# A change to a kernel

A Trainium2 kernel in Tile for eight cores. Each change is traced through the code before it is run; then its result is given, and at the end why.

## The inputs

From the reference program:

~~~python
kernel_name = 'mk_conv_preact_d2_conv_nchw256_7c378b'
~~~

The reference program's inputs, by name, type and shape, before any split over the cores:

~~~text
x: bfloat16 [2, 256, 64, 64]
L0_conv_gamma: bfloat16 [256]
L0_conv_beta: bfloat16 [256]
L0_conv_W_in: bfloat16 [1024, 256]
L0_conv_conv_w: bfloat16 [512, 1, 4]
L0_conv_conv_b: bfloat16 [512]
L0_conv_W_xp: bfloat16 [48, 512]
L0_conv_W_dt: bfloat16 [512, 16]
L0_conv_b_dt: bfloat16 [512]
L0_conv_A_log: bfloat16 [512, 16]
L0_conv_D: bfloat16 [512]
L0_conv_W_out: bfloat16 [256, 512]
L0_conv_W1: bfloat16 [1024, 256]
L0_conv_b1: bfloat16 [1024]
L0_conv_W2: bfloat16 [256, 1024]
L0_conv_b2: bfloat16 [256]
L1_conv_qkv_w: bfloat16 [768, 256]
L1_conv_qkv_b: bfloat16 [768]
~~~

## The kernel

This version passes the check below. Parts that the changes do not touch are left out, as marked.

~~~python
from concourse import mybir
import concourse.bass as bass
F32 = mybir.dt.float32
BF = mybir.dt.bfloat16
ALU = mybir.AluOpType
AF = mybir.ActivationFunctionType
AX = mybir.AxisListType
G8 = [list(range(8))]
SC = 32 ** -0.5
ENGS = (mybir.EngineType.PE, mybir.EngineType.Activation, mybir.EngineType.DVE)
ET = mybir.EngineType
THR = (50.0 * 32 ** 0.5) ** 2
LNEXP = "natural_log_exp_and_others"
def input_shard_spec():
    return {"L0_conv_A_log": (("core_a", "core_b", "hbm"), None)}
def kernel(tc, ins, outs):
    nc = tc.nc
    out = outs[0]
    x = ins["x"].rearrange("b c h w -> b c (h w)")
    W = {k[8:]: v for k, v in ins.items() if k != "x"}
    psp = nc.sync.partition_id()
    pdve = nc.vector.partition_id()
    from contextlib import ExitStack
    es = ExitStack()
    with es:
        cp = es.enter_context(tc.sbuf_pool(name="const", bufs=1))
        wk = es.enter_context(tc.sbuf_pool(name="work", bufs=1))
        dp = es.enter_context(tc.tile_pool(name="dram", bufs=2, space=bass.MemoryType.DRAM))
        misc = es.enter_context(tc.psum_pool(name="misc", bufs=2))
        yps = es.enter_context(tc.psum_pool(name="yps", bufs=1))
        sps = es.enter_context(tc.psum_pool(name="sps", bufs=2))
        pvp = es.enter_context(tc.psum_pool(name="pvp", bufs=1))
        def mp():
            return misc.tile([128, 512], F32, name="mp", tag="mp")
        def bc(ap, shape):
            return ap.to_broadcast(shape)
        xs = [cp.tile([128, 2, 4, 131], BF, name=f"xs{b}") for b in range(2)]
        with nc.allow_non_contiguous_dma(reason="small"):
            def xload(b):
                xb = x[b].rearrange("(ct p) t -> p ct t", p=128)
                nc.sync.dma_start(out=xs[b][:, :, 0, 3:131], in_=xb[:, :, bass.ds(psp * 128, 128)])
                nc.sync.dma_start(out=xs[b][:, :, 0, 0:3], in_=xb[:, :, bass.ds((psp * 128 + 4093) % 4096, 3)])
                for s in range(1, 4):
                    nc.sync.dma_start(out=xs[b][:, :, s, :], in_=xb[:, :, bass.ds(psp * 128 + (1024 * s - 3), 131)])
            xload(0)
            win_n = wk.tile([128, 4, 256], BF, name="win_n", tag="dtb", bufs=4)
            nc.scalar.dma_start(out=win_n[:], in_=W["W_in"][0:512].rearrange("(p b) c -> p b c", b=4))
            cw_n = cp.tile([128, 4, 4], BF, name="cw_n")
            nc.scalar.dma_start(out=cw_n[:], in_=W["conv_w"].rearrange("(p b) o k -> p b (o k)", b=4))
            wz_n = wk.tile([128, 4, 256], BF, name="wz_n", tag="dtb", bufs=4)
            nc.scalar.dma_start(out=wz_n[:], in_=W["W_in"][512:1024].rearrange("(p b) c -> p b c", b=4))
            wxp_n = wk.tile([48, 512], BF, name="wxp_n", tag="xy")
            nc.scalar.dma_start(out=wxp_n[:], in_=W["W_xp"][:, :])
            xload(1)
            wdt_n = cp.tile([128, 4, 16], BF, name="wdt_n")
            nc.sync.dma_start(out=wdt_n[:], in_=W["W_dt"].rearrange("(p b) r -> p b r", b=4))
            al16 = wk.tile([16, 8, 8], BF, name="al16", tag="y2", bufs=2)
            nc.sync.dma_start(out=al16[:], in_=W["A_log"].rearrange("(a b) (h n) -> a (b h) n", b=4, n=8))
            vecs = cp.tile([128, 3, 4], BF, name="vecs")
            for j, nm in enumerate(("conv_b", "b_dt", "D")):
                nc.sync.dma_start(out=vecs[:, j, :], in_=W[nm].rearrange("(p b) -> p b", b=4))
            gb = cp.tile([128, 3, 2], BF, name="gb")
            for j, nm in enumerate(("gamma", "beta", "b2")):
                nc.sync.dma_start(out=gb[:, j, :], in_=W[nm].rearrange("(ct p) -> p ct", p=128))
            wo_n = cp.tile([128, 2, 512], BF, name="wo_n", tag="qr0")
            w12_n = cp.tile([128, 2, 2048], BF, name="w12_n", tag="kr0")
            w1_n = w12_n[:, 0].rearrange("p (m c) -> p m c", c=256)
            w2_n = w12_n[:, 1].rearrange("p (k h) -> p k h", k=2)
            b1row = cp.tile([1, 1024], BF, name="b1row")
            nc.sync.dma_start(out=b1row[:], in_=W["b1"].rearrange("(o h) -> o h", o=1))
            wq_n = cp.tile([96, 256], BF, name="wq_n")
            nc.sync.dma_start(out=wq_n[:], in_=W["qkv_w"].rearrange("(z h) c -> z h c", z=3)[:, bass.ds(psp * 32, 32), :])
            bq_n = cp.tile([1, 3, 32], BF, name="bq_n")
            nc.sync.dma_start(out=bq_n[:], in_=W["qkv_b"].rearrange("(o z h) -> o z h", o=1, z=3)[:, :, bass.ds(psp * 32, 32)])
        ident = cp.tile([128, 128], BF, name="ident")
        nc.gpsimd.memset(ident[:], 1.0)
        nc.gpsimd.affine_select(out=ident[:], in_=ident[:], compare_op=ALU.is_equal, fill=0.0, base=0, pattern=[[-1, 128]], channel_multiplier=1)
        ones256 = cp.tile([128, 128], BF, name="ones256")
        nc.gpsimd.memset(ones256[:], 1.0 / 256.0)
        eps = cp.tile([128, 1], F32, name="eps")
        nc.gpsimd.memset(eps[:], 1e-5)
        gmat = cp.tile([128, 16, 8], F32, name="gmat")
# ... lines 83 to 85 left out
        mk = cp.tile([128, 8], F32, name="mk")
        nc.gpsimd.memset(mk[:], 1.0)
        nc.gpsimd.memset(mk[:, 0:1], 0.0)
        onerow = cp.tile([1, 128], BF, name="onerow")
        nc.gpsimd.memset(onerow[:], 1.0)
        hsel = cp.tile([128, 2], BF, name="hsel")
# ... lines 92 to 94 left out
        m16 = cp.tile([128, 8], F32, name="m16")
# ... lines 96 to 98 left out
        rep16 = cp.tile([16, 8, 16], BF, name="rep16")
        nc.gpsimd.tensor_copy(rep16[:], ident[0:16, 0:16].unsqueeze(1).to_broadcast([16, 8, 16]))
        sel2 = cp.tile([128, 2], F32, name="sel2")
# ... lines 102 to 104 left out
        sel = cp.tile([128, 4, 64], BF, name="sel")
        nc.gpsimd.memset(sel[:], 0.0)
        i2 = wk.tile([128, 2, 256], BF, name="i2", tag="hid")
        nc.gpsimd.memset(i2[:], 0.0)
        for ct in range(2):
            nc.gpsimd.tensor_copy(i2[:, ct, 128 * ct:128 * ct + 128], ident[:])
        brow = cp.tile([1, 3, 128], BF, name="brow")
# ... lines 112 to 114 left out
        wqt = cp.tile([128, 2, 3, 128], BF, name="wqt")
# ... lines 116 to 118 left out
        cwf = cp.tile([128, 16], F32, name="cwf")
        nc.vector.tensor_copy(cwf[:], cw_n[:].rearrange("p b k -> p (b k)"))
        diag = wk.tile([128, 16, 128], BF, name="diag", tag="h", bufs=3)
        for j in range(16):
            nc.vector.tensor_scalar(diag[:, j, :], ident[:], cwf[:, j:j + 1], None, ALU.mult)
        st = cp.tile([128, 4, 2], F32, name="st")
        stf = cp.tile([128, 4, 2], F32, name="stf")
        sta = wk.tile([128, 8, 8], F32, name="sta", tag="ym")
        for b in range(2):
            for ct in range(2):
                b6 = wk.tile([128, 6], F32, name="b6", tag="b6", bufs=4)
# ... lines 130 to 133 left out
        nc.vector.tensor_add(stf[:, :, 1], stf[:, :, 1], st[:, :, 1])
        with tc.collective(replica_groups=G8, shared_outs=[sta[:]], sems=1) as cc:
            inc = cc.remote_dma_broadcast_einops(sta[:], stf[:].rearrange("p a b -> p (a b)"), remote_sem=cc.sems[0], repeat="R p f -> S p R f")
            cc.wait_inc(cc.sems[0], inc, acquire=[sta[:]])
        seln = cp.tile([128, 16], F32, name="seln")
        nc.vector.tensor_reduce(seln[:], ident[:].rearrange("p (n a) -> p a n", a=16), axis=AX.X, op=ALU.add)
        wtap = cp.tile([128, 2, 4, 512], BF, name="wtap", tag="wtap")
        wzT = cp.tile([128, 2, 4, 128], BF, name="wzT")
        wxT = cp.tile([128, 4, 48], BF, name="wxT")
        wBC = cp.tile([128, 4, 32, 16], BF, name="wBC")
        wdT = cp.tile([16, 4, 128], BF, name="wdT")
        for b4 in range(4):
            ps = sps.tile([128, 1024], F32, name="sp", tag="sp")
# ... lines 147 to 150 left out
        for b4 in range(4):
            nc.gpsimd.tensor_copy(sel[:, b4, 16 * b4:16 * b4 + 16], seln[:])
        vf = cp.tile([128, 3, 4], F32, name="vf")
        nc.vector.tensor_copy(vf[:], vecs[:])
        gbf = cp.tile([128, 3, 2], F32, name="gbf")
        nc.vector.tensor_copy(gbf[:], gb[:])
        def gn(avg, k, nm):
            v = cp.tile([128, k], F32, name=nm + "v")
            r = cp.tile([128, k], F32, name=nm + "r")
            nmr = cp.tile([128, k], F32, name=nm + "n")
            m = avg[:, :, 0]
            nc.vector.tensor_mul(v[:], m, m)
            nc.vector.tensor_sub(v[:], avg[:, :, 1], v[:])
            nc.scalar.activation(v[:], v[:], AF.Ln, bias=eps[:])
            nc.scalar.activation(r[:], v[:], AF.Exp, scale=-0.5)
            nc.vector.scalar_tensor_tensor(nmr[:], m, -1.0, r[:], ALU.mult, ALU.mult)
            return r, nmr
        sred = cp.tile([128, 8], F32, name="sred")
        nc.vector.tensor_reduce(sred[:], sta[:].rearrange("p r f -> p f r"), axis=AX.X, op=ALU.add)
        ps = mp()
        nc.tensor.matmul(ps[:, 0:8], gmat[:].rearrange("p g e -> p (g e)"), sred[:], start=True, stop=True)
        avg1 = cp.tile([128, 4, 2], F32, name="avg1")
        nc.vector.tensor_scalar(avg1[:].rearrange("p a b -> p (a b)"), ps[:, 0:8], 0.125, None, ALU.mult)
        r1, nmr1 = gn(avg1, 4, "g1")
        def w_rest():
            ps = mp()
            psv = ps[:, 0:192].rearrange("p (b o) -> p b o", b=4)
            wxv = wxp_n[:].rearrange("o (p b) -> o b p", b=4)
            for b4 in range(4):
                nc.tensor.matmul(psv[:, b4, :], wxv[:, b4, :], ident[0:48, 0:48], start=True, stop=True)
            nc.scalar.copy(wxT[:], psv)
            nc.gpsimd.tensor_copy(wBC[:], wxT[:, :, 16:48].unsqueeze(3).to_broadcast([128, 4, 32, 16]))
            ps = mp()
            for b4 in range(4):
                nc.tensor.matmul(ps[0:16, b4 * 128:b4 * 128 + 128], wdt_n[:, b4, :], ident[:], start=True, stop=True)
            nc.scalar.copy(wdT[:].rearrange("r b p -> r (b p)"), ps[0:16, :])
        def w_z():
            for ct in range(2):
                ps = mp()
                for b4 in range(4):
                    nc.tensor.matmul(ps[:, b4 * 128:b4 * 128 + 128], wz_n[:, b4, ct * 128:ct * 128 + 128], ident[:], start=True, stop=True)
                nc.scalar.copy(wzT[:, ct].rearrange("p b q -> p (b q)"), ps[:])
        st_b = [dict() for _ in range(2)]
        def ln_a(b):
# ... lines 195 to 197 left out
            xg = wk.tile([128, 2, 524], BF, name="xg", tag="da", bufs=4)
            sq = wk.tile([128, 2, 524], BF, name="sq", tag="da", bufs=4)
            for ct in range(2):
                xf = xs[b][:, ct].rearrange("p s i -> p (s i)")
                k = 2 * b + ct
                nc.vector.tensor_scalar(xg[:, ct, :], xf, r1[:, k:k + 1], nmr1[:, k:k + 1], ALU.mult, ALU.add)
                nc.scalar.activation(sq[:, ct, :], xf, AF.Square, bias=nmr1[:, k:k + 1], scale=r1[:, k:k + 1])
            d["xg"], d["sq"] = xg, sq
            d["yn"] = cp.tile([128, 2, 4, 131], BF, name=f"yn{b}", tag="yn0" if b == 0 else "vt1")
        def ln_m(b, h):
            d = st_b[b]
            xg, sq = d["xg"], d["sq"]
            sl = slice(262 * h, 262 * h + 262)
            pp = sps.tile([128, 1024], F32, name="sp", tag="sp")
            pm, pe = pp[:, 0:262], pp[:, 512:774]
            for ct in range(2):
                nc.tensor.matmul(pm, ones256[:], xg[:, ct, sl], start=ct == 0, stop=ct == 1)
            for ct in range(2):
                nc.tensor.matmul(pe, ones256[:], sq[:, ct, sl], start=ct == 0, stop=ct == 1)
            d["lm", h] = pm, pe
        def ln_b(b, h):
# ... lines 219 to 222 left out
            va = wk.tile([128, 262], F32, name="va", tag="pe", bufs=4)
            rs = wk.tile([128, 262], F32, name="rs", tag="pe", bufs=4)
            xc = wk.tile([128, 2, 262], F32, name="xc", tag="h", bufs=3)
# ... lines 226 to 228 left out
            nc.vector.tensor_sub(va[:], pe, va[:])
            nc.scalar.activation(va[:], va[:], AF.Ln, bias=eps[:])
            nc.scalar.activation(rs[:], va[:], AF.Exp, scale=-0.5)
            d["ln", h] = xc, rs
        def ln_c(b, h):
            d = st_b[b]
            xc, rs = d["ln", h]
            sl = slice(262 * h, 262 * h + 262)
            yn = d["yn"]
            ynf = yn[:].rearrange("p c s i -> p c (s i)")
            nc.vector.tensor_mul(xc[:], xc[:], rs[:].unsqueeze(1).to_broadcast([128, 2, 262]))
            for ct in range(2):
                nc.vector.tensor_scalar(ynf[:, ct, sl], xc[:, ct], gbf[:, 0, ct:ct + 1], gbf[:, 1, ct:ct + 1], ALU.mult, ALU.add)
            if h == 0:
                nc.vector.tensor_scalar(yn[:, :, 0, 0:3], yn[:, :, 0, 0:3], mk[:, bass.ds(pdve, 1)], None, ALU.mult)
        def uz(b):
            d = st_b[b]
            if b == 0:
                d["u"] = cp.tile([128, 4, 4, 128], BF, name="u0")[:]
                d["sz"] = cp.tile([128, 4, 4, 128], BF, name="sz0")[:]
            else:
                t = cp.tile([128, 2, 4, 4, 128], BF, name="uz1", tag="kr1")
                d["u"], d["sz"] = t[:, 0], t[:, 1]
        def conv(b, pr, s0=0, n_s=4):
            d = st_b[b]
            yn, u = d["yn"], d["u"]
            w = 128 * n_s
            ps = sps.tile([128, 1024], F32, name="sp", tag="sp")
            for b2 in range(2):
                b4 = 2 * pr + b2
                pv = ps[:, 512 * b2:512 * b2 + w].rearrange("p (s i) -> p s i", s=n_s)
                n = 0
                for ct in range(2):
                    for k in range(4):
                        nc.tensor.matmul(pv, wtap[:, ct, b4, k * 128:k * 128 + 128], yn[:, ct, s0:s0 + n_s, k:k + 128], start=n == 0, stop=n == 7)
                        n += 1
            for b2 in range(2):
                b4 = 2 * pr + b2
                pv = ps[:, 512 * b2:512 * b2 + w].rearrange("p (s i) -> p s i", s=n_s)
                nc.scalar.activation(u[:, b4, s0:s0 + n_s], pv, AF.Silu, bias=vf[:, 0, b4:b4 + 1])
        def zgate(b, pr):
            d = st_b[b]
            yn, sz = d["yn"], d["sz"]
            ps = sps.tile([128, 1024], F32, name="sp", tag="sp")
            for b2 in range(2):
                b4 = 2 * pr + b2
                pv = ps[:, 512 * b2:512 * b2 + 512].rearrange("p (s i) -> p s i", s=4)
                for ct in range(2):
                    nc.tensor.matmul(pv, wzT[:, ct, b4, :], yn[:, ct, :, 3:131], start=ct == 0, stop=ct == 1)
            nc.scalar.activation(sz[:, 2 * pr:2 * pr + 2].rearrange("p b s i -> p (b s i)"), ps[:], AF.Silu)
        def pre_alloc(b):
            d = st_b[b]
            d["dd"] = wk.tile([128, 4, 8, 128], BF, name="dd", tag="dd")
            d["bct"] = wk.tile([128, 4, 4, 128], BF, name="bct", tag="bct")
            d["carry"] = cp.tile([128, 4, 2], BF, name=f"carry{b}")
        def xproj(b, s0=0, n_s=4):
            d = st_b[b]
            u, w = d["u"], 128 * n_s
            ps = mp()
            for b4 in range(4):
                nc.tensor.matmul(ps[0:16, 0:w], wxT[:, b4, 0:16], u[:, b4, s0:s0 + n_s].rearrange("p s i -> p (s i)"), start=b4 == 0, stop=b4 == 3)
            pdt = wk.tile([16, 512], BF, name="pdt", tag="t1")
            nc.vector.tensor_copy(pdt[:, 0:w], ps[0:16, 0:w])
            d["pdt"] = pdt
        def dtg(b, pr, s0=0, n_s=4):
            d = st_b[b]
            dd, pdt, u, w = d["dd"], d["pdt"], d["u"], 128 * n_s
            for b2 in range(2):
                b4 = 2 * pr + b2
                pv = mp()[:, 0:w]
                nc.tensor.matmul(pv, wdT[:, b4, :], pdt[:, 0:w], start=True, stop=True)
                nc.scalar.activation(dd[:, s0:s0 + n_s, 2 * b4, :], pv.rearrange("p (s i) -> p s i", s=n_s), AF.Softplus, bias=vf[:, 1, b4:b4 + 1])
        def dtm(b, s0=0, n_s=4):
            d = st_b[b]
            dd, u = d["dd"], d["u"]
            for b4 in range(4):
                nc.vector.tensor_mul(dd[:, s0:s0 + n_s, 2 * b4 + 1, :], dd[:, s0:s0 + n_s, 2 * b4, :], u[:, b4, s0:s0 + n_s])
        def bcg(b, j, eng, s0=0, n_s=4):
            d = st_b[b]
            u, bct, w = d["u"], d["bct"], 128 * n_s
            ps = mp()
            for b4 in range(4):
                nc.tensor.matmul(ps[:, 0:w], wBC[:, b4, 8 * j:8 * j + 8, :].rearrange("p n a -> p (n a)"), u[:, b4, s0:s0 + n_s].rearrange("p s i -> p (s i)"), start=b4 == 0, stop=b4 == 3)
            pv = ps[:, 0:w].rearrange("p (s i) -> p s i", s=n_s)
            if eng == "v":
                nc.vector.tensor_copy(bct[:, s0:s0 + n_s, j, :], pv)
            else:
                nc.scalar.copy(bct[:, s0:s0 + n_s, j, :], pv)
        def finish_pre(b):
            d = st_b[b]
            for b4 in range(4):
                nc.vector.tensor_scalar(d["u"][:, b4], d["u"][:, b4], vf[:, 2, b4:b4 + 1], None, ALU.mult)
            d["xa"] = cp.tile([128, 4, 8, 132], F32, name=f"xa{b}", tag="xa")
        def exch(b, s):
            d = st_b[b]
            dtx = dp.tile([16, 8, 8, 128], BF, name="dtx", tag="dtx", bufs=2)
            bcr = wk.tile([128, 8, 4, 128], BF, name="bcr", tag="bcr", bufs=2)
            with tc.collective(replica_groups=G8, shared_outs=[dtx[:], bcr[:]], sems=2, stream=f"b{b}") as cc:
                i2_ = cc.remote_dma_broadcast_einops(bcr[:], d["bct"][:, s].rearrange("p c i -> p (c i)"), remote_sem=cc.sems[1], repeat="R p f -> S p R f", strict_dest=False)
                cc.wait_inc(cc.sems[1], i2_, acquire=[bcr[:]])
                i1 = cc.remote_dma_broadcast_einops(dtx[:], d["dd"][:, s], remote_sem=cc.sems[0], rearrange="R (S a) j i -> S a j R i")
                cc.wait_inc(cc.sems[0], i1, acquire=[dtx[:]])
            for b4 in range(4):
                t = wk.tile([128, 2, 1024], BF, name="dtb", tag="dtb", bufs=4)
                nc.sync.dma_start(out=t[:].rearrange("p j t -> p (j t)"), in_=dtx[:, 2 * b4:2 * b4 + 2].rearrange("a j r i -> a (j r i)").unsqueeze(0).to_broadcast([8, 16, 2048]))
                d["dtb", 4 * s + b4] = t
            d["bcr", s] = bcr
        def A(b, k, nh):
            d = st_b[b]
            da = wk.tile([128, 1024], F32, name="da", tag="da", bufs=4)
            nc.scalar.activation(da[:], d["dtb", k][:, 0, :], AF.Exp, scale=aneg[:, 2 * (k % 4) + nh:2 * (k % 4) + nh + 1])
            d["da", k, nh] = da
        def Bm(b, k, pool=False):
            d = st_b[b]
            h = wk.tile([128, 2, 1024], BF, name="h", tag="h", bufs=3)
            bcr, dtb = d["bcr", k // 4], d["dtb", k]
            if pool:
                for nh in range(2):
                    e = nc.gpsimd if nh else nc.vector
                    e.tensor_mul(h[:, nh].rearrange("p (r i) -> p r i", r=8), dtb[:, 1, :].rearrange("p (r i) -> p r i", r=8), bcr[:, :, nh, :])
            else:
                nc.vector.tensor_mul(h[:].rearrange("p h (r i) -> p h r i", r=8),
                                     dtb[:, 1, :].rearrange("p (r i) -> p r i", r=8).unsqueeze(1).to_broadcast([128, 2, 8, 128]),
                                     bcr[:, :, 0:2, :].rearrange("p r h i -> p h r i"))
            d["h", k] = h
            d["hc", k] = wk.tile([128, 2, 1024], BF, name="hc", tag="hc", bufs=2)
        def Sc(b, k, nh, last=False):
            d = st_b[b]
            s, b4 = k // 4, k % 4
            h, hc = d["h", k], d["hc", k]
            init = 0.0 if s == 0 else d["carry"][:, b4, nh:nh + 1]
            nc.vector.tensor_tensor_scan(h[:, nh, :], d["da", k, nh][:], h[:, nh, :], init, ALU.mult, ALU.add)
            e = nc.vector if last else nc.gpsimd
            e.tensor_mul(hc[:, nh].rearrange("p (r i) -> p r i", r=8), h[:, nh].rearrange("p (r i) -> p r i", r=8), d["bcr", s][:, :, 2 + nh, :])
            if s < 3:
                nc.gpsimd.tensor_copy(d["carry"][:, b4, nh:nh + 1], h[:, nh, 1023:1024])
        def C(b, k):
            d = st_b[b]
            s, b4 = k // 4, k % 4
            if b4 == 0:
                d["yp"] = yps.tile([128, 512], F32, name="yp", tag="yp")
            yp, hc = d["yp"], d["hc", k]
            for nh in range(2):
                for hf in range(2):
                    nc.tensor.matmul(yp[64 * hf:64 * hf + 64, :], sel[:, b4, :],
                                     hc[:, nh, :].rearrange("p (r i) -> p r i", r=8)[:, :, 64 * hf:64 * hf + 64],
                                     start=b4 == 0 and nh == 0, stop=b4 == 3 and nh == 1, skip_group_check=True)
        def D(b, s, eng):
            d = st_b[b]
            ys = wk.tile([128, 8, 64], BF, name="ys", tag="ys", bufs=1)
            if eng == "v":
                nc.vector.tensor_copy(ys[:].rearrange("p r i -> p (r i)"), d["yp"][:])
            else:
                nc.scalar.copy(ys[:].rearrange("p r i -> p (r i)"), d["yp"][:])
            yt = wk.tile([128, 8, 64], BF, name="yt", tag="yt", bufs=1)
            with tc.collective(replica_groups=G8, shared_outs=[yt[:]], sems=1, stream=f"b{b}") as cc:
                i1 = cc.remote_dma_broadcast_einops(yt[:], ys[:], remote_sem=cc.sems[0], rearrange="R (j a) S i -> S (R a) j i", sizes={"a": 16})
                cc.wait_inc(cc.sems[0], i1, acquire=[yt[:]])
            d["yt", s] = yt
        woT = cp.tile([128, 4, 256], BF, name="woT")
        w1T = cp.tile([128, 2, 1024], BF, name="w1T")
        w2T = cp.tile([128, 8, 256], BF, name="w2T")
        bqf = cp.tile([128, 3], F32, name="bqf")
        xsel = cp.tile([128, 2, 64], BF, name="xsel")
        def w_out():
            wov = wo_n[:].rearrange("c ct (p b) -> c ct b p", b=4)
            for ct in range(2):
                ps = mp()
                for b4 in range(4):
                    nc.tensor.matmul(ps[:, b4 * 128:b4 * 128 + 128], wov[:, ct, b4, :], ident[:], start=True, stop=True)
                nc.scalar.copy(woT[:, :, ct * 128:ct * 128 + 128], ps[:].rearrange("p (b c) -> p b c", b=4))
            nc.vector.memset(xsel[:, :, 32:64], 0.0)
            nc.vector.tensor_copy(xsel[:, :, 0:32], i2[:, :, bass.ds(pdve * 32, 32)])
        def w_1(ct):
            for g in range(2):
                ps = mp()
                for m in range(4):
                    nc.tensor.matmul(ps[:, m * 128:m * 128 + 128], w1_n[:, 4 * g + m, ct * 128:ct * 128 + 128], ident[:], start=True, stop=True)
                nc.scalar.copy(w1T[:, ct, 512 * g:512 * g + 512], ps[:])
        def w_2(ct):
            for g in range(2):
                ps = mp()
                for m in range(4):
                    nc.tensor.matmul(ps[:, m * 128:m * 128 + 128], w2_n[:, ct, (4 * g + m) * 128:(4 * g + m) * 128 + 128], ident[:], start=True, stop=True)
                nc.scalar.copy(w2T[:, 4 * g:4 * g + 4, ct * 128:ct * 128 + 128], ps[:].rearrange("p (m c) -> p m c", m=4))
        def w_q():
# ... lines 415 to 427 left out
        def P1a(b, s):
            d = st_b[b]
            yt, ud = d["yt", s], d["u"]
            t1 = wk.tile([128, 4, 128], BF, name="t1", tag="t1", bufs=1)
            for hf in range(2):
                nc.vector.tensor_add(t1[:, :, 64 * hf:64 * hf + 64], yt[:, 4 * hf:4 * hf + 4, :], ud[:, :, s, 64 * hf:64 * hf + 64])
            ym = wk.tile([128, 4, 128], BF, name="ym", tag="ym", bufs=1)
            nc.vector.tensor_mul(ym[:], t1[:], d["sz"][:, :, s, :])
            d["ym"] = ym
        def PW(b):
            d = st_b[b]
            ym = d["ym"]
            ps = mp()
            for ct in range(2):
                for b4 in range(4):
                    nc.tensor.matmul(ps[:, ct * 128:ct * 128 + 128], woT[:, b4, ct * 128:ct * 128 + 128], ym[:, b4, :], start=b4 == 0, stop=b4 == 3)
            d["pw"] = ps
        def P1b(b, s):
            d = st_b[b]
            ps, yn = d["pw"], d["yn"]
            y2 = wk.tile([128, 2, 128], BF, name="y2", tag="y2", bufs=2)
            if b == 0:
                xy = wk.tile([128, 2, 128], F32, name="xy", tag="xy", bufs=1)[:]
            else:
                if s == 0:
                    hp = cp.tile([128, 2, 4, 512], BF, name="hp", tag="wtap")
                    d["hp"] = hp[:, 0].rearrange("p (s h) q -> p s (h q)", s=2)
                    d["xya"] = hp[:, 1].rearrange("p s q -> p (s q)").bitcast(F32).rearrange("p (s c i) -> p s c i", s=4, c=2)
                    for z in range(2):
                        d["hidv", z] = d["hp"][:, z].rearrange("p (m i) -> p m i", m=8)
                xy = d["xya"][:, s]
            nc.vector.tensor_add(xy, ps[:, 0:256].rearrange("p (c i) -> p c i", c=2), yn[:, :, s, 3:131])
            nc.vector.tensor_copy(y2[:], xy)
            for ct in range(2):
                nc.vector.scalar_tensor_tensor(xy[:, ct], xy[:, ct], gbf[:, 2, ct:ct + 1], xs[b][:, ct, s, 3:131], ALU.add, ALU.add)
            d["y2"], d["xyv", s] = y2, xy
            if b == 0 or s > 1:
                d["hidv", s] = wk.tile([128, 8, 128], BF, name="hid", tag="hid", bufs=1)[:]
        def P2a(b, s, g):
# ... lines 467 to 469 left out
            for m in range(4):
                o = ps[:, m * 128:m * 128 + 128]
                mm = 4 * g + m
                for ct in range(2):
                    nc.tensor.matmul(o, w1T[:, ct, mm * 128:mm * 128 + 128], y2[:, ct, :], start=ct == 0, stop=False)
                nc.tensor.matmul(o, b1row[:, mm * 128:mm * 128 + 128], onerow[:], start=False, stop=True)
            if b == 1 and s < 2:
                nc.vector.tensor_copy(d["hp"][:, s, 512 * g:512 * g + 512], ps[:])
            else:
                d["pg", g] = ps
        def G(b, s):
            d = st_b[b]
            for g in range(2):
                nc.scalar.activation(d["hidv", s][:, 4 * g:4 * g + 4, :].rearrange("p m i -> p (m i)"), d["pg", g][:], AF.Gelu)
            if b == 1 and s == 2:
                hp = d["hp"].rearrange("p s h -> p (s h)")
                nc.scalar.activation(hp, hp, AF.Gelu)
        def P2b(b, s):
            d = st_b[b]
            hid = d["hidv", s]
            ps = mp()
            for ct in range(2):
                for m in range(8):
                    nc.tensor.matmul(ps[:, ct * 128:ct * 128 + 128], w2T[:, m, ct * 128:ct * 128 + 128], hid[:, m, :], start=m == 0, stop=m == 7)
            d["pf", s] = ps
        def P3(b, s):
            d = st_b[b]
            ps, xy, xa = d["pf", s], d["xyv", s], d["xa"]
            pay32t = wk.tile([128, 132], F32, name="pay", tag="pay", bufs=2)
            pay = pay32t[:, 0:128].bitcast(BF)
            nc.vector.tensor_add(pay[:, 0:256], ps[:, 0:256], xy.rearrange("p c i -> p (c i)"))
            pst = wk.tile([128, 2, 2], F32, name="pst", tag="pst", bufs=2)
            pay32 = pay32t[:, 128:132].rearrange("p (c k) -> p c k", c=2)
            for ct in range(2):
                b6 = wk.tile([128, 6], F32, name="b6", tag="b6", bufs=4)
                nc.vector.bn_stats(out=b6[:], in_=pay[:, ct * 128:ct * 128 + 128])
                nc.vector.bn_aggr(out=pst[:, ct, :], in_=b6[:])
            nc.vector.tensor_copy(pay32[:, :, 0], pst[:, :, 0])
            nc.vector.tensor_mul(pst[:, :, 0], pst[:, :, 0], pst[:, :, 0])
            nc.vector.tensor_add(pay32[:, :, 1], pst[:, :, 0], pst[:, :, 1])
            with tc.collective(replica_groups=G8, shared_outs=[xa[:, s]], sems=1, stream=f"b{b}") as cc:
                i1 = cc.remote_dma_broadcast_einops(xa[:, s], pay32t[:], remote_sem=cc.sems[0], repeat="R p f -> S p R f")
                cc.wait_inc(cc.sems[0], i1, acquire=[xa[:, s]])
        def prep_a(b):
            d = st_b[b]
            sr = cp.tile([128, 4], F32, name="sr", tag="sr")
            x32 = d["xa"][:].rearrange("p s r f -> p (s r) f")[:, :, 128:132]
            nc.vector.tensor_reduce(sr[:], x32.rearrange("p q f -> p f q"), axis=AX.X, op=ALU.add)
            d["sr"] = sr
        def prep_b(b):
# ... lines 520 to 522 left out
            avg = cp.tile([128, 2, 2], F32, name="avg", tag="avg")
            nc.vector.tensor_scalar(avg[:].rearrange("p a b -> p (a b)"), ps[:, 0:4], 1.0 / 32.0, None, ALU.mult)
            m = avg[:, :, 0]
            v = cp.tile([128, 2], F32, name="g2v", tag="g2v")
            nc.vector.tensor_mul(v[:], m, m)
            nc.vector.tensor_sub(v[:], avg[:, :, 1], v[:])
            mh = cp.tile([128, 2, 2], BF, name="mh", tag="mh")
# ... lines 530 to 532 left out
        def prep_c(b):
            d = st_b[b]
            v = d["g2v"]
            nc.scalar.preload_act_table_set(LNEXP)
            r = cp.tile([128, 2], F32, name="g2r", tag="g2r")
            nc.scalar.activation(v[:], v[:], AF.Ln, bias=eps[:])
            nc.scalar.activation(r[:], v[:], AF.Exp, scale=-0.5)
            ws = cp.tile([128, 2, 384], BF, name="ws", tag="ws")
            for ct in range(2):
                nc.vector.tensor_scalar(ws[:, ct, :], wqt[:, ct].rearrange("p z o -> p (z o)"), r[:, ct:ct + 1], None, ALU.mult)
            d["ws"] = ws
        def prep_d(b):
# ... lines 545 to 550 left out
            bz = cp.tile([128, 3], F32, name=f"bz{b}")
# ... lines 552 to 556 left out
            d["qr"] = cp.tile([128, 4, 512], BF, name=f"qr{b}")
            d["xo"] = cp.tile([128, 4, 512], BF, name=f"xo{b}")
            d["kr"] = cp.tile([128, 4096], BF, name=f"kr{b}")
            d["vt"] = cp.tile([128, 32, 64], BF, name=f"vt{b}")
            nc.gpsimd.memset(d["vt"][:, :, 32:64], 1.0)
            d["ns"] = cp.tile([128, 4, 2, 8], F32, name="ns", tag="ns")
        def kev(b, c, n, ps, eng):
            d = st_b[b]
            o = d["kr"][:, 512 * c:512 * (c + n)]
            if eng == "a":
                nc.scalar.activation(o, ps, AF.Identity, bias=d["bz"][:, 1:2])
            else:
                nc.vector.tensor_scalar(o, ps, d["bz"][:, 1:2], None, ALU.add)
        def kmm(b, c, ps):
            d = st_b[b]
            s, hf = c // 2, c % 2
            for ct in range(2):
                nc.tensor.matmul(ps.rearrange("p (r i) -> p r i", r=4), d["ws"][:, ct, 128:256], d["xb"][s][:, 4 * hf:4 * hf + 4, 128 * ct:128 * ct + 128], start=ct == 0, stop=ct == 1)
        def K(b, c, eng="v"):
            ps = mp()
            kmm(b, c, ps[:])
            kev(b, c, 1, ps[:], eng)
        def KP(b, p, eng):
            ps = sps.tile([128, 1024], F32, name="sp", tag="sp")
            for hf in range(2):
                kmm(b, 2 * p + hf, ps[:, 512 * hf:512 * hf + 512])
            kev(b, 2 * p, 2, ps[:], eng)
        def Na(b, c):
            d = st_b[b]
            sk = wk.tile([128, 1024], BF, name="sk", tag="hid", bufs=1)
            sq = wk.tile([128, 512], BF, name="sq", tag="t1", bufs=1)
            k = d["kr"][:, 1024 * c:1024 * c + 1024]
            nc.vector.tensor_mul(sk[:], k, k)
            nc.vector.tensor_mul(sq[:], d["qr"][:, c], d["qr"][:, c])
            d["sk"], d["sq"] = sk, sq
        def Nb(b, c):
            d = st_b[b]
            ps = mp()
            for j in range(4):
                nc.tensor.matmul(ps[:, 2 * j:2 * j + 2], d["sq"][:, 128 * j:128 * j + 128], hsel[:], start=True, stop=True)
            for j in range(8):
                nc.tensor.matmul(ps[:, 8 + j:9 + j], d["sk"][:, 128 * j:128 * j + 128], hsel[:, 0:1], start=True, stop=True)
            nc.vector.tensor_copy(d["ns"][:, c], ps[:, 0:16].rearrange("p (z j) -> p z j", z=2))
        def Q(b, s):
            d = st_b[b]
            ws, xb, bz, qr = d["ws"], d["xb"], d["bz"], d["qr"]
            ps = mp()
            for h in range(2):
                for ct in range(2):
                    nc.tensor.matmul(ps[64 * h:64 * h + 64].rearrange("p (r i) -> p r i", r=4), ws[:, ct, 64 * h:64 * h + 64], xb[s][:, 4 * h:4 * h + 4, 128 * ct:128 * ct + 128], start=ct == 0, stop=ct == 1, skip_group_check=True)
            nc.vector.tensor_scalar(qr[:, s, :], ps[:], bz[:, 0:1], None, ALU.add)
        def X(b, s):
            d = st_b[b]
            xb, bz, xo = d["xb"], d["bz"], d["xo"]
            xp = mp()
            for h in range(2):
                for ct in range(2):
                    nc.tensor.matmul(xp[64 * h:64 * h + 64].rearrange("p (r i) -> p r i", r=4), xsel[:, ct, :], xb[s][:, 4 * h:4 * h + 4, 128 * ct:128 * ct + 128], start=ct == 0, stop=ct == 1, skip_group_check=True)
            nc.vector.tensor_scalar(xo[:, s, :], xp[:], bz[:, 2:3], None, ALU.add)
        def V(b, c):
            d = st_b[b]
            ws, xb, vt = d["ws"], d["xb"], d["vt"]
            ps = mp()
            for j in range(16):
                jj = 16 * c + j
                for ct in range(2):
                    nc.tensor.matmul(ps[:, 32 * j:32 * j + 32], xb[jj // 8][:, jj % 8, 128 * ct:128 * ct + 128], ws[:, ct, 256:288], start=ct == 0, stop=ct == 1)
            nc.vector.tensor_copy(vt[:, 16 * c:16 * c + 16, 0:32], ps[:].rearrange("p (j o) -> p j o", j=16))
        def guard(b):
            d = st_b[b]
            mx = cp.tile([128, 2], BF, name="gmx", tag="gmx")
            nc.vector.tensor_reduce(mx[:], d["ns"][:].rearrange("p c z j -> p z c j"), axis=AX.XY, op=ALU.max)
            ps = mp()
            for z in range(2):
                nc.tensor.matmul(ps[0:1, 128 * z:128 * z + 128], mx[:, z:z + 1], ident[:], start=True, stop=True)
            m2 = cp.tile([1, 2], F32, name="gm2", tag="gm2")
            nc.vector.tensor_reduce(m2[:], ps[0:1, 0:256].rearrange("p (z j) -> p z j", z=2), axis=AX.X, op=ALU.max)
            fl = cp.tile([1, 1], mybir.dt.int32, name="gfl", tag="gfl")
            nc.vector.tensor_scalar(fl[:], m2[:, 0:1], m2[:, 1:2], THR, ALU.mult, ALU.is_ge)
            d["fl"] = fl
        def true_max(b):
            d = st_b[b]
            qf, kr = d["qr"][:].rearrange("p b c -> p (b c)"), d["kr"]
            with tc.For_i(0, 2048, 128) as i:
                qs = wk.tile([128, 128], BF, name="qs", tag="t1", bufs=1)
                nc.vector.tensor_copy(qs[:], qf[:, bass.ds(i, 128)])
                for h in range(2):
                    q = qs[64 * h:64 * h + 32, :]
                    mm = wk.tile([128, 8], F32, name="mm", tag="b6", bufs=4)
                    for g in range(8):
                        sp = sps.tile([128, 1024], F32, name="sp", tag="sp")
                        nc.tensor.matmul(sp[:, 0:512], q, kr[64 * h:64 * h + 32, 512 * g:512 * g + 512], start=True, stop=True)
                        nc.vector.tensor_reduce(mm[:, g:g + 1], sp[:, 0:512], axis=AX.X, op=ALU.max)
                    m1 = wk.tile([128, 1], F32, name="m1", tag="pst", bufs=2)
                    nc.vector.tensor_reduce(m1[:], mm[:], axis=AX.X, op=ALU.max)
                    hl = wk.tile([128, 34], BF, name="hl", tag="y2", bufs=2)
# ... lines 653 to 655 left out
                    ps = sps.tile([128, 1024], F32, name="sp", tag="sp")
# ... lines 657 to 659 left out
        def redo(b, pv):
            d = st_b[b]
            kr = d["kr"]
            def one(k, v, start, stop):
                sp = sps.tile([128, 1024], F32, name="sp", tag="sp")
                for h in range(2):
                    nc.tensor.matmul(sp[:, 512 * h:512 * h + 512], k[64 * h:64 * h + 64, :], d["qr"][64 * h:64 * h + 64, 0, :], start=True, stop=True)
                pe = wk.tile([128, 1024], BF, name="pe", tag="pe", bufs=4)
                nc.scalar.activation(pe[:], sp[:], AF.Exp, scale=SC)
                for h in range(2):
                    nc.tensor.matmul(pv[64 * h:64 * h + 64, :], v, pe[:, 512 * h:512 * h + 512], start=start, stop=stop, skip_group_check=True)
            vf_ = d["vt"][:].rearrange("p j o -> p (j o)")
            one(kr[:, 0:128], vf_[:, 0:64], True, False)
            with tc.For_i(1, 31) as j:
                ks = wk.tile([128, 128], BF, name="ks", tag="t1", bufs=1)
                nc.vector.tensor_copy(ks[:], kr[:, bass.ds(j * 128, 128)])
                vs = wk.tile([128, 64], BF, name="vs", tag="y2", bufs=2)
                nc.vector.tensor_copy(vs[:], vf_[:, bass.ds(j * 64, 64)])
                one(ks, vs[:], False, False)
            one(kr[:, 3968:4096], vf_[:, 1984:2048], False, True)
        class Att:
            def __init__(self, b):
                self.b, self.d, self.i, self.sp, self.pend, self.ns = b, st_b[b], 0, {}, [], 0
                self.lim = 32
                self.later = []
                self.nxt = None
            def S(self):
                d, i = self.d, self.ns
                blk, j = divmod(i, 32)
                sp = sps.tile([128, 1024], F32, name="sp", tag="sp")
                for h in range(2):
                    nc.tensor.matmul(sp[:, 512 * h:512 * h + 512], d["kr"][64 * h:64 * h + 64, 128 * j:128 * j + 128], d["qr"][64 * h:64 * h + 64, blk, :], start=True, stop=True)
                self.sp[i] = sp
                self.ns += 1
            def E(self, sp):
                pe = wk.tile([128, 1024], BF, name="pe", tag="pe", bufs=4)
                nc.scalar.activation(pe[:], sp[:], AF.Exp, scale=SC)
                return pe
            def PV(self, j, pe, pv):
                for h in range(2):
                    nc.tensor.matmul(pv[64 * h:64 * h + 64, :], self.d["vt"][:, j, :], pe[:, 512 * h:512 * h + 512], start=j == 0, stop=j == 31, skip_group_check=True)
            def step(self):
                i = self.i
                blk, j = divmod(i, 32)
                while self.ns < min(i + 2, self.lim):
                    self.S()
                pe = self.E(self.sp.pop(i))
                if self.ns < min(i + 3, self.lim):
                    self.S()
# ... lines 709 to 719 left out
            def end(self):
                while self.pend:
                    self.pop()
                while self.later and self.b == 1:
                    self.later.pop(0)[1]()
            def pop(self):
                blk, j, pe = self.pend.pop(0)
                if j == 0:
                    self.pv = pvp.tile([128, 512], F32, name="pv", tag="pv")
                self.PV(j, pe, self.pv)
                if j == 31:
                    if blk == 0:
                        self.check()
                    self.norm(blk)
            def check(self):
                b, d = self.b, self.d
                if b == 0:
                    warm(10, woT[:, 0, :])
                flag = nc.values_load(d["fl"][0:1, 0:1], min_val=0, max_val=1)
                with tc.If(flag > 0):
                    true_max(b)
                    redo(b, self.pv)
                self.ns, self.lim = 32, 128
            def norm(self, blk):
                b, pv = self.b, self.pv
                pc = wk.tile([128, 512], F32, name="pc", tag="pc", bufs=1)
# ... lines 746 to 750 left out
                rr = wk.tile([128, 512], F32, name="rr", tag="rr", bufs=1)
# ... lines 752 to 763 left out
                def n2():
                    ps = mp()
                    for c in range(4):
                        nc.tensor.matmul(ps[:, 2 * c:2 * c + 2], pc[:, 128 * c:128 * c + 128], sel2[:], start=True, stop=True)
                    rec = wk.tile([128, 8], F32, name="rec", tag="rec")
                    rh = wk.tile([128, 2, 8], BF, name="rh", tag="rh")
                    nc.vector.reciprocal(rec[:], ps[:, 0:8])
                    nc.vector.tensor_copy(rh[:, 0], rec[:])
                    nc.vector.tensor_sub(rh[:, 1], rec[:], rh[:, 0])
                    t["rh"] = rh
                def n3():
                    ps = mp()
                    rh = t["rh"]
                    for h in range(2):
                        for c in range(4):
                            for z in range(2):
                                nc.tensor.matmul(ps[64 * h:64 * h + 64, 128 * c:128 * c + 128], rh[:, z, 2 * c + h:2 * c + h + 1].to_broadcast([128, 64]), ident[:], start=z == 0, stop=z == 1, skip_group_check=True)
                    nc.vector.tensor_mul(rr[:], pc[:], ps[:])
                    for h in range(2):
                        nc.vector.tensor_add(fo[:, 512 * h:512 * h + 512], rr[64 * h:64 * h + 32, :], xo[64 * h:64 * h + 32, blk, :])
                self.later += [(self.i + 2, n2), (self.i + 5, n3), (self.i + 10, lambda: self.send(blk, fo))]
            def send(self, blk, fo, h=None):
                b = self.b
                w = 1024 if h is None else 512
                c0 = 1024 * blk + 512 * (h or 0)
                fa = dp.tile([32, 8, w], BF, name="fa", tag="fa" if h is None else "fah", bufs=2)
                with tc.collective(replica_groups=G8, shared_outs=[fa[:]], sems=1, stream="out") as cc:
                    i1 = cc.remote_dma_broadcast_einops(fa[:], fo, remote_sem=cc.sems[0], repeat="R p f -> S p R f")
                    cc.wait_inc(cc.sems[0], i1, acquire=[fa[:]])
                nc.sync.dma_start(out=out[b].rearrange("(r c) h w -> c r (h w)", c=32)[:, :, c0:c0 + w], in_=fa[:])
        def warm(n, src):
            ps = mp()
            for _ in range(n):
                nc.tensor.matmul(ps[:, 0:256], ones256[:], src, start=True, stop=True)
# ... lines 798 to 809 left out
        ln_c(0, 1)
        xproj(0, 0, 2)
        for j in range(4):
            bcg(0, j, "v", 0, 2)
        dtg(0, 0, 0, 2)
        dtg(0, 1, 0, 2)
        dtm(0, 0, 2)
        with nc.allow_non_contiguous_dma(reason="small"):
            nc.scalar.dma_start(out=wo_n[:], in_=W["W_out"].rearrange("(ct p) d -> p ct d", p=128))
            nc.scalar.dma_start(out=w1_n, in_=W["W1"].rearrange("(m p) c -> p m c", p=128))
            nc.scalar.dma_start(out=w2_n, in_=W["W2"].rearrange("(ct p) h -> p ct h", p=128))
        exch(0, 0)
        exch(0, 1)
        ps = mp()
        nc.tensor.matmul(ps[:, 0:64], rep16[:].rearrange("a n c -> a (n c)"), al16[:].rearrange("a q n -> a (q n)"), start=True, stop=True)
        am = wk.tile([128, 8, 8], F32, name="am", tag="ys")
        nc.vector.tensor_mul(am[:], ps[:, 0:64].rearrange("p (q n) -> p q n", n=8), m16[:].unsqueeze(1).to_broadcast([128, 8, 8]))
        aneg = cp.tile([128, 8], F32, name="aneg")
# ... lines 828 to 842 left out
        for k in range(16):
# ... lines 844 to 856 left out
                P2b(0, s - 1)
            if k == 2:
                dtm(0, 2, 2)
            if k == 11:
                dtm(1)
            if k == 1:
                xproj(0, 2, 2)
            if k:
                C(0, k - 1)
            if b4 == 0 and s:
                D(0, s - 1, "a")
                if s < 3:
                    exch(0, s + 1)
            Sc(0, k, 1, last=k == 15)
            if b4 == 1 and s:
                P1a(0, s - 1)
                PW(0)
            if b4 == 2 and s:
                G(0, s - 1)
            if b4 == 3 and s and k < 15:
                P3(0, s - 1)
            if k == 0:
                conv(0, 0, 2, 2)
                conv(0, 1, 2, 2)
                zgate(0, 0)
                zgate(0, 1)
            if k == 1:
                dtg(0, 0, 2, 2)
                dtg(0, 1, 2, 2)
            if k == 2:
                for j in range(4):
# ... lines 888 to 893 left out
            if k == 4:
                w_2(0)
                w_2(1)
            if k == 5:
                uz(1)
                conv(1, 0)
            if k == 7:
                conv(1, 1)
            if k == 8:
                zgate(1, 0)
                zgate(1, 1)
            if k == 9:
                pre_alloc(1)
                xproj(1)
            if k == 10:
                dtg(1, 0)
                dtg(1, 1)
            if k == 11:
                bcg(1, 0, "a")
                bcg(1, 1, "a")
            if k == 12:
                bcg(1, 2, "a")
                bcg(1, 3, "a")
            if k == 13:
# ... lines 918 to 952 left out
        at = Att(0)
        task = {}
        def add(i, f, *a):
            task.setdefault(i, []).append((f, a))
# ... lines 957 to 972 left out
        T = {2: 4, 3: 12, 4: 20, 5: 27}
# ... lines 974 to 1031 left out
        at.nxt = Att(1)
# ... lines 1033 to 1040 left out
        at = at.nxt
# ... lines 1042 to 1049 left out
~~~

## The check

Each version is built for the chip and then run in the instruction-level simulator with its race detector on. The run must end, and the outputs must be finite and agree with the reference within bounds. A version can fail by a data race, a semaphore race, a deadlock, NaN or inf, wrong values, a read of memory that it has not written, or a refusal by the build. The simulator fills memory that was never written with NaN and refuses most reads of bytes that still belong to an earlier tile. Tile gives a tile its slot at its first write; tiles of one tag take their slots in the order in which the code first writes them, while other ready work may be reordered; a deadlock over slots is found when the kernel is built.

## Change 1, to the kernel above

~~~diff
--- before.py
+++ after.py
@@ -262,6 +262,12 @@
                     for k in range(4):
                         nc.tensor.matmul(pv, wtap[:, ct, b4, k * 128:k * 128 + 128], yn[:, ct, s0:s0 + n_s, k:k + 128], start=n == 0, stop=n == 7)
                         n += 1
+            d["cv", pr] = ps
+            if b == 0:
+                conv_a(b, pr, s0, n_s)
+        def conv_a(b, pr, s0=0, n_s=4):
+            d = st_b[b]
+            u, ps, w = d["u"], d["cv", pr], 128 * n_s
             for b2 in range(2):
                 b4 = 2 * pr + b2
                 pv = ps[:, 512 * b2:512 * b2 + w].rearrange("p (s i) -> p s i", s=n_s)
@@ -275,20 +281,30 @@
                 pv = ps[:, 512 * b2:512 * b2 + 512].rearrange("p (s i) -> p s i", s=4)
                 for ct in range(2):
                     nc.tensor.matmul(pv, wzT[:, ct, b4, :], yn[:, ct, :, 3:131], start=ct == 0, stop=ct == 1)
-            nc.scalar.activation(sz[:, 2 * pr:2 * pr + 2].rearrange("p b s i -> p (b s i)"), ps[:], AF.Silu)
+            d["zg", pr] = ps
+            if b == 0:
+                zgate_a(b, pr)
+        def zgate_a(b, pr):
+            d = st_b[b]
+            nc.scalar.activation(d["sz"][:, 2 * pr:2 * pr + 2].rearrange("p b s i -> p (b s i)"), d["zg", pr][:], AF.Silu)
         def pre_alloc(b):
             d = st_b[b]
             d["dd"] = wk.tile([128, 4, 8, 128], BF, name="dd", tag="dd")
             d["bct"] = wk.tile([128, 4, 4, 128], BF, name="bct", tag="bct")
             d["carry"] = cp.tile([128, 4, 2], BF, name=f"carry{b}")
-        def xproj(b, s0=0, n_s=4):
+        def xproj(b, s0=0, n_s=4, ev=True):
             d = st_b[b]
             u, w = d["u"], 128 * n_s
             ps = mp()
             for b4 in range(4):
                 nc.tensor.matmul(ps[0:16, 0:w], wxT[:, b4, 0:16], u[:, b4, s0:s0 + n_s].rearrange("p s i -> p (s i)"), start=b4 == 0, stop=b4 == 3)
+            d["xp"] = ps
+            if ev:
+                xproj_ev(b, w)
+        def xproj_ev(b, w=512):
+            d = st_b[b]
             pdt = wk.tile([16, 512], BF, name="pdt", tag="t1")
-            nc.vector.tensor_copy(pdt[:, 0:w], ps[0:16, 0:w])
+            nc.vector.tensor_copy(pdt[:, 0:w], d["xp"][0:16, 0:w])
             d["pdt"] = pdt
         def dtg(b, pr, s0=0, n_s=4):
             d = st_b[b]
@@ -298,6 +314,17 @@
                 pv = mp()[:, 0:w]
                 nc.tensor.matmul(pv, wdT[:, b4, :], pdt[:, 0:w], start=True, stop=True)
                 nc.scalar.activation(dd[:, s0:s0 + n_s, 2 * b4, :], pv.rearrange("p (s i) -> p s i", s=n_s), AF.Softplus, bias=vf[:, 1, b4:b4 + 1])
+        def dtg_p(b, pr):
+            d = st_b[b]
+            ps = sps.tile([128, 1024], F32, name="sp", tag="sp")
+            for b2 in range(2):
+                nc.tensor.matmul(ps[:, 512 * b2:512 * b2 + 512], wdT[:, 2 * pr + b2, :], d["pdt"][:], start=True, stop=True)
+            d["dg", pr] = ps
+        def dtg_a(b, pr):
+            d = st_b[b]
+            for b2 in range(2):
+                b4 = 2 * pr + b2
+                nc.scalar.activation(d["dd"][:, :, 2 * b4, :], d["dg", pr][:, 512 * b2:512 * b2 + 512].rearrange("p (s i) -> p s i", s=4), AF.Softplus, bias=vf[:, 1, b4:b4 + 1])
         def dtm(b, s0=0, n_s=4):
             d = st_b[b]
             dd, u = d["dd"], d["u"]
@@ -814,10 +841,6 @@
         dtg(0, 0, 0, 2)
         dtg(0, 1, 0, 2)
         dtm(0, 0, 2)
-        with nc.allow_non_contiguous_dma(reason="small"):
-            nc.scalar.dma_start(out=wo_n[:], in_=W["W_out"].rearrange("(ct p) d -> p ct d", p=128))
-            nc.scalar.dma_start(out=w1_n, in_=W["W1"].rearrange("(m p) c -> p m c", p=128))
-            nc.scalar.dma_start(out=w2_n, in_=W["W2"].rearrange("(ct p) h -> p ct h", p=128))
         exch(0, 0)
         exch(0, 1)
         ps = mp()
@@ -857,8 +880,10 @@
                 P2b(0, s - 1)
             if k == 2:
                 dtm(0, 2, 2)
-            if k == 11:
+            if k == 10:
                 dtm(1)
+            if k == 7:
+                xproj_ev(1)
             if k == 1:
                 xproj(0, 2, 2)
             if k:
@@ -868,6 +893,15 @@
                 if s < 3:
                     exch(0, s + 1)
             Sc(0, k, 1, last=k == 15)
+            if k == 5:
+                conv_a(1, 0)
+                conv_a(1, 1)
+            if k == 6:
+                zgate_a(1, 0)
+                zgate_a(1, 1)
+            if k == 9:
+                dtg_a(1, 0)
+                dtg_a(1, 1)
             if b4 == 1 and s:
                 P1a(0, s - 1)
                 PW(0)
@@ -875,6 +909,11 @@
                 G(0, s - 1)
             if b4 == 3 and s and k < 15:
                 P3(0, s - 1)
+            if k == 0:
+                with nc.allow_non_contiguous_dma(reason="small"):
+                    nc.scalar.dma_start(out=wo_n[:], in_=W["W_out"].rearrange("(ct p) d -> p ct d", p=128))
+                    nc.scalar.dma_start(out=w1_n, in_=W["W1"].rearrange("(m p) c -> p m c", p=128))
+                    nc.scalar.dma_start(out=w2_n, in_=W["W2"].rearrange("(ct p) h -> p ct h", p=128))
             if k == 0:
                 conv(0, 0, 2, 2)
                 conv(0, 1, 2, 2)
@@ -894,24 +933,22 @@
             if k == 4:
                 w_2(0)
                 w_2(1)
-            if k == 5:
                 uz(1)
                 conv(1, 0)
-            if k == 7:
                 conv(1, 1)
-            if k == 8:
+            if k == 5:
                 zgate(1, 0)
                 zgate(1, 1)
-            if k == 9:
+            if k == 6:
+                xproj(1, ev=False)
+            if k == 8:
                 pre_alloc(1)
-                xproj(1)
+                dtg_p(1, 0)
+                dtg_p(1, 1)
             if k == 10:
-                dtg(1, 0)
-                dtg(1, 1)
-            if k == 11:
                 bcg(1, 0, "a")
                 bcg(1, 1, "a")
-            if k == 12:
+            if k == 11:
                 bcg(1, 2, "a")
                 bcg(1, 3, "a")
             if k == 13:
~~~

### Trace

1. The hunks in order.
 - `conv` stores its `sp` tile as `d["cv", pr]`. `conv_a` does the Silu, at once for b 0, later for b 1.
 - `zgate` is split in the same way through `d["zg", pr]` and `zgate_a`.
 - `xproj` gains `ev` and stores its `mp` tile as `d["xp"]`. `xproj_ev` writes `pdt` (tag `t1`).
 - New `dtg_p` and `dtg_a` compute dt for b 1 through one two-bank `sp` tile per pair, instead of two `mp` tiles.
 - The loads of `wo_n`, `w1_n`, `w2_n` move from before `exch(0, 0)` to the end part of k=0.
 - `dtm(1)` moves from k=11 to 10, and `xproj_ev(1)` is placed at k=7.
 - `conv_a(1)` is placed at k=5, `zgate_a(1)` at 6 and `dtg_a(1)` at 9, each after `Sc(0, k, 1)`.
 - `uz(1)` and both convs move to k=4, `zgate` to 5, `xproj` to 6, `pre_alloc` and `dtg_p` to 8, `bcg` to 10 and 11.

2. PSUM space. `misc` holds 2 banks, `yps` 1, `sps` 2 x 2 = 4, `pvp` 1, so 8 in all. No pool grows. Each `dtg_p` half is 512 fp32 = 2 KiB, one bank, written at `512 * b2`. The Trainium skill's limit of one bank per matmul output holds, and each half is one group with `start=True, stop=True`.

3. Do the held `sp` tiles run out of slots? At k=4 `conv(1, 0)` and `conv(1, 1)` take both slots and hold them. The next printed `sp` users are `zgate(1, 0)` and `zgate(1, 1)` at the end of k=5. In k=5 `conv_a(1, 0)` and `conv_a(1, 1)` come earlier in the body and read both. The zgate pair is held until `zgate_a` in k=6. The next is `dtg_p` at k=8, read by `dtg_a` at k=9. Within each hold, the printed calls are `w_2`, `PW`, `bcg` and `P2b`, all on `mp()`, while `C` uses `yp`. No third `sp` is requested while two are held in the printed lines. P2a's allocation line is left out. Its results `d["pg", g]` are 512 wide; which pool they take is not visible.

4. Does holding the `xproj` result starve `misc`? At k=6 `G(0, 0)` reads both `pg` tiles, and only afterwards does `xproj(1, ev=False)` take an `mp`. At k=7 `P2b(0, s - 1)` takes a second one, in code before `xproj_ev(1)`. Two tiles are live in two slots: `xp` and `pf`. `xproj_ev(1)` then releases the first and `P3(0, 0)` the second. If `pg` sits in `misc`, its two tiles are released by `G` before `xproj` needs a slot. Nothing printed requests a third before `xproj_ev`. It closes, though with no slot to spare between `P2b` and `xproj_ev`.

5. `pdt` shares tag `t1`, with one slot (`wk` has `bufs=1`). First writes in code order: `P1a(0, 0)` at k=5, `pdt` at k=7, `P1a(0, 1)` at k=9. The k=5 `t1` is last read by the `ym` multiply in `P1a` itself. `pdt` is last read by the four matmuls of `dtg_p` at the end of k=8, before the k=9 `P1a`. So no reader of `pdt` is traced after its slot passes on. `dtg_a` reads PSUM, not `pdt`.

6. `dd` and `bct` have one slot each. Is `pre_alloc(1)` at k=8 too early for batch 0? At k=8, b4=0, s=2, so `exch(0, s + 1)` is `exch(0, 3)`, the last reader of the old `dd` and `bct`. It precedes `pre_alloc(1)` in the body. `d = st_b[b]` separates the names of the two batches. The first write of the new `dd` is `dtg_a(1, 0)` at k=9, and of the new `bct` is `bcg(1, 0, "a")` at k=10. Both follow the exchange, and Tile makes them wait for its reads.

7. Can that wait form a cycle? ScalarE, strict FIFO by the Trainium skill, stands at `dtg_a(1, 0)` until the sends of `exch(0, 3)` have read `dd`. Those sends need `bcr` slots on all cores, which belonged to s=1. The `bcr` of s=1 is last read by `Sc(0, 7, 1)`, traced before. The `dtx` of s=1 is read by the loads of `dtb` 4 to 7, which need slots of `dtb` 0 to 3, consumed by work on k 0 to 3. The loads of `dtb` 8 to 11 need k 4 to 7 consumed. None needs ScalarE work after k=9's `dtg_a`. The loads of `dtb` 12 to 15 do need later consumption, but they come after the sends. No cycle.

8. Order of producers for b 1. `u`: `uz(1)` at k=4, written by `conv_a` at k=5 for all four b4 with defaults `s0=0, n_s=4`, read by `xproj` at k=6. `sz`: `zgate_a` at k=6 fills both pairs. `dd` even planes: `dtg_a` at k=9 covers 2 * b4 for b4 0 to 3. Odd planes: `dtm(1)` at k=10. `bct` j 0 to 3: k=10 and 11. The exchange of batch 1 and `finish_pre(1)` are not printed before k=13. Reading `u` unscaled in `bcg` at k=10 and 11 is earlier than before, so it cannot now fall behind the D scaling.

9. Does `conv(1, 0)` at k=4 find `yn` of batch 1 written? The `ln_c(1, h)` calls lie in left-out lines; they preceded the old k=5 conv. Whether any falls between the end of k=4 and the old place cannot be read. The printed body of k=4 and the printed part of k=5 hold none. The left-out start of the body also carries the P1b and P2a calls. No failure follows from printed lines.

10. Weight loads moved behind the k=0 `Sc`. `w_2` reads `w2_n` at k=4, after the load. The first use of `woT` is `PW(0)` at k=5. The calls of `w_out` and `w_1` are left out, so whether they follow k=0 is not visible. The six left-out lines from the k=2 bcg loop to k=4 can hold them, next to `w_2`. Tags `qr0` and `kr0` still see the weights first and `qr0`/`kr0` of `prep_d` later. The same scalar queue and access patterns are used, inside the same `allow_non_contiguous_dma`.

11. Batch 0 paths. `conv(0, pr, 2, 2)` calls `conv_a` with s0 = 2 and n_s = 2, so w = 256 as before. `zgate` calls `zgate_a(0, pr)` over the same slice. `xproj(0, 2, 2)` passes w = 256 to `xproj_ev`. The values are identical. `d["cv", pr]` is overwritten only after its reader is traced.

12. Operands. `dtg_a` reads a PSUM view `[128, 4, 128]` into `dd[:, :, 2 * b4, :]` of the same shape in SBUF, bias `[128, 1]` fp32; `wdT` has 16 partitions, matching `pdt`. Legal for ScalarE and TensorE.

13. Weighing. No fault follows from the printed lines. The riskiest new access is the pair of conv results held in both `sp` slots from k=4 to 5; `conv_a(1, 0)` and `conv_a(1, 1)` ahead of `zgate(1, 0)` in k=5 close it. The remaining doubt is the left-out calls of `ln_c(1, h)`, `w_out` and `w_1`. A pass is the forecast.

Verdict before the run: it passes the check (chance of passing: 83 in 100).

### Result

The version passed the check.

## Why change 1 passed

A near version deadlocked:

~~~text
concourse.bass_interp.DeadlockException: Deadlock detected!
Tile pdt_1001 (needed by I-1002, InstTensorCopy from kernel.py::307) is waiting for a slot of tag 'xy' of pool 'work' (bufs=1); all of that tag's slots are held by xy_925.
Tile da_1028 (needed by I-1029, InstActivation from kernel.py::366) is waiting for a slot of tag 'da' (without tag= or offset=, a tile's tag is its name) of pool 'work' (bufs=4); all of that tag's slots are held by da_1026, da_915, da_973, da_975.
If the tiles on a line above must be live at the same time, raise bufs= for their tag or give some of them another tag.
[cut]
~~~

From that version to this one:

~~~diff
--- before.py
+++ after.py
@@ -304,5 +304,5 @@
         def xproj_ev(b, w=512):
             d = st_b[b]
-            pdt = wk.tile([16, 512], BF, name="pdt", tag="xy" if b else "t1")
+            pdt = wk.tile([16, 512], BF, name="pdt", tag="t1")
             nc.vector.tensor_copy(pdt[:, 0:w], d["xp"][0:16, 0:w])
             d["pdt"] = pdt
~~~

The place most easily broken is the slot for `pdt` of batch 1. `xproj_ev(1)` now runs at k=7, between batch 0's `P1b` and `P3`.

In the near version `pdt` took tag `"xy" if b else "t1"`. That tag has one slot. `P1b(0, 0)` fills it with `xy`, which lives until `P3(0, 0)` reads it in `nc.vector.tensor_add(pay[:, 0:256], ps[:, 0:256], xy.rearrange(...))`. At k=7 `xproj_ev(1)` stands before `P3(0, s - 1)` in the body, so `pdt` asks for the slot while its holder still awaits a reader written later. The message says this: `pdt_1001` waits for tag `'xy'`, "held by xy_925". The line naming `da_1028` is likely a consequence; the message does not prove that.

With `tag="t1"` the slot's previous holder is the `t1` of `P1a(0, 0)` at k=5, last read by the `ym` multiply inside `P1a`. `pdt` is last read by `dtg_p` at k=8, before `P1a(0, 1)` at k=9.

The deciding rule comes from the code's order and the message: where an engine issues its instructions in the order written, as VectorE does here under `manual_schedule`, it may first write a new tile of a one-slot tag only after the holder's last reader on that engine is written. The near version was refused while being built, so nothing of it reaches a chip.

The trace in hindsight. The forecast was right. Step 5 decided it: `t1` at k=5, `pdt` at k=7, readers at k=8, next `t1` at k=9, all as printed. One sentence of step 3 is false, without harm to its conclusion: of the calls it lists within the holds, `w_2` stands before `conv(1, 0)` in k=4, `PW` after `conv_a` in k=5 and after `dtg_a` in k=9, `P2b` runs at k=7 and k=11, and `bcg` for batch 1 at k=10 and 11. Of the printed calls that write PSUM only `C` falls inside a hold. Step 3 left the pool of P2a's result open, and steps 9 and 10 rested on left-out calls of `ln_c(1, h)`, `w_out` and `w_1`; the pass settles, for the simulator, that none of them deadlocks or reads unwritten data. Step 7's claim of no cycle over `dd` is borne out by the build.

To carry over. When a producer is moved earlier in a software-pipelined loop, check for each one-slot tag it uses that the current holder's last reader is written before the new tile's first write, and that its own last reader precedes the next user of the tag.
